# A change to a kernel

A Trainium2 kernel in raw Bass. Each change is traced through the code before it is run; then its result is given, and at the end why.

## The inputs

From the reference program:

~~~python
kernel_name = 'mk_macaron_d1_jaxref_r8_848dd0'
~~~

The reference program's inputs, by name, type and shape:

~~~text
L0_attn_x: float32 [8, 256, 128]
L0_attn_Wq: float32 [128, 128]
L0_attn_bq: float32 [128]
L0_attn_Wk: float32 [128, 32]
L0_attn_bk: float32 [32]
L0_attn_Wv: float32 [128, 32]
L0_attn_bv: float32 [32]
L0_attn_Wo: float32 [128, 128]
L0_attn_bo: float32 [128]
L0_ffn_Wqkv: float32 [6, 128, 3072]
L0_ffn_q_scale: float32 [6, 64]
L0_ffn_k_scale: float32 [6, 64]
L0_ffn_Wo: float32 [6, 1024, 128]
L0_ffn_ln_g: float32 [6, 128]
L0_ffn_ln_b: float32 [6, 128]
L0_ffn_W1: float32 [6, 128, 682]
L0_ffn_b1: float32 [6, 682]
L0_ffn_W2: float32 [6, 341, 128]
L0_ffn_b2: float32 [6, 128]
~~~

## The kernel

This version passes the check below. Parts that the changes do not touch are left out, as marked.

~~~python
from contextlib import ExitStack
import numpy as np
import concourse.bass as bass
from concourse import mybir
F32 = mybir.dt.float32
F32R = mybir.dt.float32r
BF16 = mybir.dt.bfloat16
ALU = mybir.AluOpType
ACT = mybir.ActivationFunctionType
AX_X = mybir.AxisListType.X
P = 128
DIM = 128
DEPTH = 6
HEADS = 16
DIM_HEAD = 64
HALF = DIM_HEAD // 2
WINDOW = 32
# ... lines 18 to 20 left out
M_HEADS = 16
M_GROUPS = 4
M_DIM = DIM // M_HEADS
M_REP = M_HEADS // M_GROUPS
B = 8
T = 256
TOKENS = B * T
TILES = T // P
GH = 4
PAIRS = GH * DIM_HEAD // P
GCOLS = GH * DIM_HEAD
# ... lines 32 to 34 left out
KEYS = 2 * WINDOW
BAND = P + WINDOW
KPAD = T + WINDOW
CHUNK = 512
CHUNKS = TOKENS // CHUNK
FFN_ROWS = [128, 128, DIM_INNER - 256]
FFN_BLOCKS = len(FFN_ROWS)
MASKED = -1.0e30
LN_EPS = 1e-5
INV_NORM_MAX = 1e12
SQ_SCALE = 2.0**16
ACT_SET = "natural_log_exp_and_others"
GELU_SET = "gelu_and_others"
# ... lines 48 to 53 stand in the diff
    inv_freq = f(1.0) / np.power(f(10000.0), half / f(DIM_HEAD))
    t = np.arange(T, dtype=f)
    angle = (t[:, None] * inv_freq[None, :]).astype(f)
    base = ((half + f(0.4 * DIM_HEAD)) / f(1.4 * DIM_HEAD)).astype(f)
    power = ((t - f(T // 2)) / f(WINDOW // 2)).astype(f)
    scale = np.power(base[None, :], power[:, None]).astype(f)
    cos, sin = np.cos(angle), np.sin(angle)
    for_qk = (scale * f(QK_SCALE), f(1.0) / scale)
    own = np.stack([np.concatenate([cos * s, cos * s], 1) for s in for_qk], 1)
    partner = np.stack([np.concatenate([-sin * s, sin * s], 1) for s in for_qk], 1)
    rows = np.stack([own, partner], 1).reshape(TILES, P, 2, 2, DIM_HEAD).transpose(1, 2, 0, 3, 4)
    return np.ascontiguousarray(rows.astype(f))
def window_mask():
    a = np.arange(P)[:, None, None] % WINDOW
    window = np.arange(2)[None, :, None] * (P // WINDOW) + np.arange(P)[:, None, None] // WINDOW
    k = np.arange(KEYS)[None, None, :]
    seen = (k >= a) & (k <= a + WINDOW) & ((window > 0) | (k >= WINDOW))
    return np.where(seen, 0.0, MASKED).astype(np.float32)
def middle_rotary():
    f = np.float32
    freq = np.exp(-(np.arange(0, M_DIM, 2, dtype=f) / f(M_DIM)) * np.log(f(10000.0))).astype(f)
    angle = (np.arange(T, dtype=f)[:, None] * freq).astype(f)
    d = np.arange(P) % M_DIM
    cos, sin = np.cos(angle)[:, d // 2].T, np.sin(angle)[:, d // 2].T
# ... lines 78 to 84 stand in the diff
        "centre": (np.eye(P) - 1.0 / P).astype(f),
        "average": np.full((P, P), 1.0 / P, f),
        "rotary": rotary_constants().reshape(P, -1),
# ... lines 88 to 93 stand in the diff
    out = io["out"]
    values = constants()
    const_dram = {n: nc.inline_tensor(v, name="const_" + n).ap() for n, v in values.items()}
    with ExitStack() as ctx:
        def sb(name, shape, dt=F32):
            return ctx.enter_context(nc.sbuf_tensor(name, shape, dt))
        def sem(name):
            return ctx.enter_context(nc.semaphore(name))
        ps_pair = [ctx.enter_context(nc.psum_tensor(f"ps_pair{i}", [P, 2, 512], F32)) for i in range(4)]
        bank = [ps_pair[i // 2][:, i % 2, :] for i in range(8)]
        m_out = bank[0].rearrange("p (a n) -> p a n", a=2)[:, :, 0:M_HEADS * (M_DIM + 1)].rearrange("p a (h d) -> p a h d", d=M_DIM + 1)
        cst = {n: sb("c_" + n, list(v.shape)) for n, v in values.items()}
        ident = cst["identity"]
        rot = cst["rotary"][:, :].rearrange("p (r a n) -> p r a n", r=2, a=TILES)
        ident_bf = sb("ident_bf", [P, P], BF16)
        mask_bf = sb("mask_bf", [P, 2, KEYS], BF16)
        causal_bf = sb("causal_bf", [P, P], BF16)
# ... lines 111 to 132 left out
        rotated = sb("rotated", [P, TILES * 2 * GCOLS])
        qk_norm = sb("qk_norm", [P, TILES * 2 * GCOLS])
# ... lines 135 to 154 left out
        m_w = sb("m_w", [P, 4, P])
        m_wk = sb("m_wk", [P, 2 * M_GROUPS * M_DIM])
        m_wo = sb("m_wo", [P, DIM])
        m_bo = sb("m_bo", [P, 1])
        m_brow = sb("m_brow", [1, 4, P])
        m_bin = sb("m_bin", [1, P + 2 * M_GROUPS * M_DIM])
# ... lines 161 to 174 stand in the diff
            "consts_loaded", "x_loaded", "consts_ready", "m_loaded",
            "w_qkv_loaded", "w_o_loaded", "w_scale_loaded", "w_ln_loaded", "w_1_loaded", "w_2_loaded",
            "x_turned", "x_kept", "out_summed", "out_turned", "out_kept", "out_stored",
            "w_rounded", "w_split", "xs_ready", "xs_split", "tables_ready",
            "qk_ready", "v_ready", "qk_turned", "s_ready", "pt_ready", "pv_ready", "y_ready",
            "squared", "v_saved", "qk_kept", "exped", "lookback_saved", "pt_saved", "sqsum_logged", "rnorm_ready", "out_saved",
            "rotated_parts", "sqsum_ready", "qk_normed", "x_updated", "max_ready", "shifted_scores", "sum_ready", "prec_ready",
# ... lines 182 to 189 stand in the diff
                   for f in ("ln_in", "ln_mid", "ln_out")}
        def final_before(stack):
            return stack + 1
        def each_unit(engine, stack, unit):
            U0, G0 = stack * UNITS, stack * DEPTH
            for u in range(3):
                unit(U0 + u, u, G0, u)
            with engine.Fori(3, B) as u:
                unit(U0 + u, u, G0, 3)
            with engine.Fori(1, DEPTH) as layer:
                for u in range(3):
# ... lines 201 to 206 stand in the diff
            return isinstance(u, int) and u < units
        def ln_tensor(pe, q, src, started):
            def centre(c):
                pe.wait_ge(started[0], started[1] + (c + 1 if started[2] else 0))
                if c >= 2:
                    pe.wait_ge(q["scaled"], c - 1)
                pe.matmul(bank[c % 2], cst["centre"][:, :], src[:, c * CHUNK:(c + 1) * CHUNK],
# ... lines 214 to 221 left out
        def ln_scalar(act, q):
# ... lines 223 to 227 left out
            def rstd(c):
                act.wait_ge(q["var"], c + 1)
                if c >= 2:
                    act.wait_ge(q["scaled"], c - 1)
                act.activation(ln_rstd[:, c % 2, :], bank[2], ACT.Ln, bias=eps_col[:, 0:1]).then_inc(q["logged"], 1)
                act.wait_ge(q["logged"], c + 1)
                act.activation(ln_rstd[:, c % 2, :], ln_rstd[:, c % 2, :], ACT.Exp, scale=-0.5).then_inc(q["rstd"], 1)
            return square, rstd
        def ln_vector(dve, q, dst):
            for c in range(CHUNKS):
                dve.wait_ge(q["rstd"], c + 1)
                nc.vector.tensor_tensor(dst[:, c * CHUNK:(c + 1) * CHUNK], bank[c % 2], ln_rstd[:, c % 2, :], ALU.mult).then_inc(q["scaled"], 1)
# ... lines 240 to 247 left out
        def _(sp):
            for n in values:
                sp.dma_start(cst[n][:, :], const_dram[n]).then_inc(s["consts_loaded"], 16)
            x_in = io["L0_attn_x"].rearrange("b (h p) d -> p (b h) d", p=P)
            sp.dma_start(by_token[:, :].rearrange("p (n d) -> p n d", d=DIM), x_in).then_inc(s["x_loaded"], 16)
            def load_layer(G, final):
# ... lines 254 to 261 left out
                if final is not None:
                    sp.wait_ge(s["y_ready"], 2 * G * B)
# ... lines 264 to 296 left out
        def _(pe):
# ... lines 298 to 302 left out
            def proj_qk(N, g, first):
                if not (first and g == 0):
                    pe.wait_ge(s["rotated_parts"], N)
                for tile in range(TILES):
                    mm = split_product(bank[tile], tile, slice(g * 3 * GCOLS, g * 3 * GCOLS + 2 * GCOLS))
                mm.then_inc(s["qk_ready"], 1)
            def proj_v(N, g, first):
# ... lines 310 to 313 left out
                for tile in range(TILES):
                    mm = split_product(bank[6][:, tile * GCOLS:(tile + 1) * GCOLS], tile,
                                       slice(g * 3 * GCOLS + 2 * GCOLS, (g + 1) * 3 * GCOLS))
                mm.then_inc(s["v_ready"], 1)
            def turn_qk(N, saved):
# ... lines 319 to 321 left out
                for pair in range(PAIRS):
                    for i in range(2):
                        for tile in range(TILES):
                            at = ((tile * 2 + i) * PAIRS + pair) * P
                            mm = pe.transpose(bank[4 + pair][:, (i * TILES + tile) * P:(i * TILES + tile + 1) * P], qk_norm[:, at:at + P], ident[:, :])
                mm.then_inc(s["qk_turned"], 1)
            def scores(N, g, first):
                if not (first and g == 1):
                    pe.wait_ge(s["shifted_scores"], N - 1)
                pe.matmul(bank[3].rearrange("p (f h k) -> p f h k", f=2, h=GH), ident_bf[:, :],
                          mask_bf[:, :, :].unsqueeze(2).broadcast_to((P, 2, GH, KEYS)), start=True, stop=False,
                          skip_group_check=True)
# ... lines 334 to 357 left out
            def attend(N, g, values):
# ... lines 359 to 361 left out
                for pair in range(PAIRS):
                    for hf in range(2):
                        for odd in range(2):
# ... lines 365 to 367 left out
                            if hf == 0:
                                mm = pe.matmul(to[:, 0:BAND], v, bandT[:, h, 0:BAND], start=True, stop=False, skip_group_check=True)
                            else:
                                mm = pe.matmul(to[:, P:T], v, bandT[:, h, BAND:BAND + P], start=False, stop=True, skip_group_check=True)
                mm.then_inc(s["pv_ready"], 1)
            def project_half(half, saved, turned):
# ... lines 374 to 376 left out
                for i in range(n):
                    c = half * n + i
                    mm = pe.matmul(bank[7][:, T:2 * T], wo[:, c, :], outT[:, c, :], start=(i == 0), stop=(i == n - 1))
# ... lines 380 to 388 left out
            def feed_gates(U, u, G, updated, turned):
# ... lines 390 to 394 left out
                for m, rows in enumerate(FFN_ROWS):
                    o = DIM_INNER + m * P
                    mm = pe.matmul(f_at[m][0:rows, :], w1[:, o:o + rows], f_norm[:, :], start=True, stop=True)
                mm.then_inc(s["f_gates"], 1)
            def feed_values(U):
                pe.wait_ge(s["f_gelued"], U - 1)
                for m, rows in enumerate(FFN_ROWS):
                    mm = pe.matmul(f_at[m][0:rows, :], w1[:, m * P:m * P + rows], f_norm[:, :], start=True, stop=True)
                mm.then_inc(s["f_values"], 1)
            def feed_down(U, u, G):
# ... lines 405 to 407 left out
                for m, rows in enumerate(FFN_ROWS):
                    mm = pe.matmul(f_at[0], w2[0:rows, m, :], f_h[0:rows, m, :], start=(m == 0), stop=(m == FFN_BLOCKS - 1))
                mm.then_inc(s["f_y"], 1)
            def stack_body(stack):
                def unit(U, u, G, lag):
                    feed = lag >= 2
                    first = lag == 0
                    for g in range(GROUPS):
                        N = U * GROUPS + g
                        stage = stages(g, lag)
                        if g == 0:
                            pe.wait_ge(s["xs_split"], U + stack + 1)
                        if old_weights(u, 1):
                            pe.wait_ge(s["w_split"], G * GROUPS + g + 1)
                        proj_qk(N, g, first)
                        if g == 3 and feed:
                            feed_gates(U, u, G, 2 * U - 1, N - 3)
                        if g == 2 and feed:
                            feed_variance(U)
                        if stage[1]:
                            turn_qk(N, stage[4])
                        if stage[4]:
                            attend(N, g, N)
                        if g == 0 and lag >= 2:
                            if not old_weights(u, 2):
                                pe.wait_ge(s["w_o_loaded"], (G + 1) * 16)
                            project_half(1, N - 4, N - 3)
                        if g == 1 and lag >= 3:
                            feed_down(U, u, G)
                        if g == 2 and lag >= 1:
                            if not old_weights(u, 1):
                                pe.wait_ge(s["w_o_loaded"], (G + 1) * 16)
                            project_half(0, N - 4, N - 3)
                        if g == 3 and feed:
                            feed_values(U)
                        proj_v(N, g, first)
                        if stage[1]:
                            scores(N, g, first)
                        if stage[3]:
                            read = None
                            if g == 0 and lag >= 2:
                                read = (s["x_updated"], 2 * U - 2)
                            elif g == 2 and lag >= 1:
                                read = (s["x_updated"], 2 * U - 1)
                            elif g == 3 and feed:
                                read = (s["f_mixed"], U - 1)
                            turn_probs(N, g, read)
                        if g == 1 and feed:
                            feed_centre(U, final_before(stack) + U - 2)
# ... lines 457 to 487 left out
            for c in range(CHUNKS):
                for i in range(4):
                    t = c * 4 + i
                    mm = pe.transpose(bank[4 + c][:, i * P:(i + 1) * P], by_token[:, t * P:(t + 1) * P], ident[:, :])
                mm.then_inc(s["x_turned"], 1)
            one_behind(*ln_tensor(pe, ln_sems["ln_in"], baseT, (s["x_kept"], 0, True)))
            pe.wait_ge(s["consts_ready"], 1)
            stack_body(0)
            one_behind(*ln_tensor(pe, ln_sems["ln_mid"], baseT, (s["out_summed"], 0, True)))
            pe.wait_ge(s["m_prepared"], 1)
            for i in range(4):
                mm = pe.matmul(bank[3][:, i:i + 1], m_brow[:, i, :], ones_row[:, 0:1], start=True, stop=True)
# ... lines 500 to 570 stand in the diff
                pe.wait_ge(s["out_summed"], CHUNKS + c + 1)
                for i in range(4):
                    t = c * 4 + i
                    mm = pe.transpose(bank[4 + c][:, i * P:(i + 1) * P], baseT[:, t * P:(t + 1) * P], ident[:, :])
                mm.then_inc(s["out_turned"], 1)
        @block.scalar
        def _(act):
            def copy_shifted(u):
                nc.scalar.copy(xs_hi[0:64, :], xT[0:64, bass.ds(u * T, T)])
                nc.scalar.copy(xs_hi[64:P, 1:T], xT[64:P, bass.ds(u * T, T - 1)]).then_inc(s["xs_ready"], 1)
            def keep_qk(N, g, first):
# ... lines 582 to 587 left out
                nc.scalar.copy(kblock[64:P, :, 1, WINDOW:KPAD], turned[64:P, :, T:2 * T]).then_inc(s["qk_kept"], 1)
            def save_out(N, g, projected):
# ... lines 590 to 593 left out
                nc.scalar.copy(outT[:, 2 * gp:2 * gp + 2, :].rearrange("p a t -> p (a t)"), bank[6]).then_inc(s["out_saved"], 1)
            def save_turned(N, used):
                act.wait_ge(s["pt_ready"], N - 2)
                if used is not None:
                    act.wait_ge(s["pv_ready"], used)
                nc.scalar.copy(bandT[:, :, P:BAND], bank[7][:, 0:P].rearrange("p (h q) -> p h q", h=GH)).then_inc(s["lookback_saved"], 1)
                nc.scalar.copy(bandT[:, :, 0:P], bank[4].rearrange("p (h q) -> p h q", h=GH))
                nc.scalar.copy(bandT[:, :, BAND:BAND + P], bank[5].rearrange("p (h q) -> p h q", h=GH)).then_inc(s["pt_saved"], 1)
            def exponentials(N, g):
                act.wait_ge(s["shifted_scores"], N - 1)
                own = probs[:, g % 2, :, :]
                nc.scalar.activation(own, own, ACT.Exp).then_inc(s["exped"], 1)
            def save_values(N, g):
                act.wait_ge(s["v_ready"], N + 1)
                nc.scalar.copy(vals[:, g, :, :].rearrange("p a n -> p (a n)"), bank[6]).then_inc(s["v_saved"], 1)
            def inverse_norms(N, first):
# ... lines 610 to 612 left out
                nc.scalar.activation(rnorm[:, :], sqsum[:, :], ACT.Ln, scale=SQ_SCALE).then_inc(s["sqsum_logged"], 1)
                act.wait_ge(s["sqsum_logged"], N + 1)
                nc.scalar.activation(rnorm[:, :], rnorm[:, :], ACT.Exp, scale=-0.5,
                                     bias=rnorm_col[:, 0:1]).then_inc(s["rnorm_ready"], 1)
            def round_weights(G, g):
# ... lines 618 to 620 left out
                nc.scalar.copy(w_hi[:, cols], wqkv[:, cols]).then_inc(s["w_rounded"], 1)
# ... lines 622 to 624 left out
            def feed_rstd(U):
                act.wait_ge(s["f_var"], U - 1)
                nc.scalar.activation(f_rstd[:, :], bank[2][:, T:2 * T], ACT.Ln, bias=eps_col[:, 0:1]).then_inc(s["f_logged"], 1)
                act.wait_ge(s["f_logged"], U - 1)
                nc.scalar.activation(f_rstd[:, :], f_rstd[:, :], ACT.Exp, scale=-0.5).then_inc(s["f_rstd_ready"], 1)
# ... lines 630 to 637 left out
            def unit(U, u, G, lag):
                feed = lag >= 2
                first = lag == 0
                new_layer = old_weights(u, 1)
                for g in range(GROUPS):
                    N = U * GROUPS + g
                    stage = stages(g, lag)
                    if new_layer and g == 0:
                        round_weights(G, 0)
                    act.wait_ge(s["qk_ready"], N + 1)
                    if not (first and g == 0):
                        act.wait_ge(s["sqsum_ready"], N)
                    nc.scalar.activation(squares[:, :].rearrange("p (a n) -> p a n", a=TILES), ps_pair[0][:, :, :],
                                         ACT.Square).then_inc(s["squared"], 1)
                    if new_layer and g < GROUPS - 1:
                        round_weights(G, g + 1)
                    if feed and g == 3:
                        feed_gelu(U, u, G)
                    if stage[1]:
                        keep_qk(N, g, first)
                    if stage[4]:
                        save_out(N, g, {0: 2 * U - 3, 2: 2 * U - 2}.get(g) if lag >= 2 else None)
                    if stage[2] and not (feed and g == 3):
                        exponentials(N, g)
                    if feed and g == 2:
                        feed_rstd(U)
                    if g < 3:
                        inverse_norms(N, first and g == 0)
                        if feed and g == 2:
                            nc.scalar.preload_act_table_set(GELU_SET)
                        save_values(N, g)
                    else:
                        if feed:
                            nc.scalar.preload_act_table_set(ACT_SET)
                        act.wait_ge(s["v_ready"], N + 1)
                        copy_shifted((u + 1) % B)
                        inverse_norms(N, False)
                        if feed:
                            exponentials(N, g)
                    if stage[3]:
                        save_turned(N, N - 3 if stage[4] else None)
                    if feed and g == 1:
                        feed_square(U)
            def stack_body(stack):
# ... lines 682 to 700 left out
                save_turned(N + 2, N - 1)
                save_out(N + 3, 3, None)
                feed_square(U + 1)
                feed_rstd(U + 1)
                feed_gelu(U + 1, 1, G)
            act.wait_ge(s["consts_ready"], 1)
            one_behind(*ln_scalar(act, ln_sems["ln_in"]))
# ... lines 708 to 743 stand in the diff
        def _(dve):
            def tables(G0):
                dve.wait_ge(s["w_scale_loaded"], G0 * 16 + 16)
                for n, tab in enumerate((tab_a, tab_b)):
                    last = nc.vector.tensor_tensor(tab[:, :, :], rot[:, n, :, :], qk_rows[:, n:n + 1, :].broadcast_to((P, TILES, 2 * DIM_HEAD)), ALU.mult)
                last.then_inc(s["tables_ready"], 1)
                dve.wait_ge(s["tables_ready"], G0 + 1)
            def split_weights(G):
                cols = slice(0, 3 * GCOLS)
                dve.wait_ge(s["w_rounded"], G * GROUPS + 1)
                nc.vector.tensor_tensor(w_lo[:, cols], wqkv[:, cols], w_hi[:, cols].bitcast(F32), ALU.subtract).then_inc(s["w_split"], 1)
            heads = "p (n h d) -> p n h d"
            def sum_exponentials(N, g, used):
# ... lines 757 to 759 left out
                nc.vector.tensor_reduce(psum_row[:, :], probs[:, g % 2, :, :], AX_X, ALU.add).then_inc(s["sum_ready"], 1)
# ... lines 761 to 764 left out
            def norm_qk(N, turned):
# ... lines 766 to 770 left out
                nc.vector.scalar_tensor_tensor(out=qk_norm[:, :].rearrange(by_head, d=DIM_HEAD),
                                               in0=rnorm[:, :].unsqueeze(2).broadcast_to((P, TILES * 2 * GH, DIM_HEAD)), scalar=INV_NORM_MAX,
                                               in1=rotated[:, :].rearrange(by_head, d=DIM_HEAD),
                                               op0=ALU.min, op1=ALU.mult).then_inc(s["qk_normed"], 1)
            def shift_scores(N, g, placed):
                dve.wait_ge(s["s_ready"], N)
                sc = bank[3].rearrange("p (i k) -> p i k", k=KEYS)
                nc.vector.tensor_reduce(nmax[:, :], sc, AX_X, ALU.max, negate=True).then_inc(s["max_ready"], 1)
# ... lines 779 to 781 left out
                nc.vector.tensor_tensor(probs[:, (g - 1) % 2, :, :], sc, nmax[:, :].unsqueeze(2).broadcast_to((P, 2 * GH, KEYS)),
                                        ALU.add).then_inc(s["shifted_scores"], 1)
            def update_x(count, u):
                dve.wait_ge(s["y_ready"], count)
                at = xT[:, bass.ds(u * T, T)]
                nc.vector.tensor_tensor(at, bank[7][:, T:2 * T], at, ALU.add).then_inc(s["x_updated"], 1)
# ... lines 788 to 790 left out
            def feed_scale(U, u, G):
# ... lines 792 to 794 left out
                nc.vector.scalar_tensor_tensor(out=f_norm[:, :], in0=bank[2][:, 0:T], scalar=ln_cols[:, 0:1], in1=f_rstd[:, :],
                                               op0=ALU.mult, op1=ALU.mult).then_inc(s["f_scaled"], 1)
                dve.wait_ge(s["f_scaled"], U - 1)
                nc.vector.tensor_scalar(f_norm[:, :], f_norm[:, :], ln_cols[:, 1:2], None, ALU.add).then_inc(s["f_normed"], 1)
# ... lines 799 to 814 left out
            def stack_body(stack):
                def unit(U, u, G, lag):
                    feed = lag >= 2
                    first = lag == 0
                    for g in range(GROUPS):
# ... lines 820 to 834 left out
                        for half in range(2):
                            own, partner = (slice(x * HALF, (x + 1) * HALF) for x in (half, 1 - half))
                            part = nc.vector.tensor_tensor(b4[:, :, :, own], qk[:, :, :, partner],
# ... lines 838 to 889 left out
            def add_half(stack):
                dve.wait_ge(s["f_x"], final_before(stack) + (stack + 1) * UNITS)
                for c in range(CHUNKS):
                    at = slice(c * CHUNK, (c + 1) * CHUNK)
                    nc.vector.scalar_tensor_tensor(out=baseT[:, at], in0=xT[:, at], scalar=0.5, in1=baseT[:, at],
                                                   op0=ALU.mult, op1=ALU.add).then_inc(s["out_summed"], 1)
# ... lines 896 to 911 left out
            ln_vector(dve, ln_sems["ln_in"], xT)
            dve.wait_ge(ln_sems["ln_in"]["scaled"], CHUNKS)
# ... lines 914 to 916 left out
            ln_vector(dve, ln_sems["ln_mid"], xT)
            dve.wait_ge(s["m_loaded"], 16 * 8)
            pairs = "p (n two) -> p n two"
            for to, frm in ((m_w[:, 1, :], m_w[:, 0, :]), (m_brow[:, 1, :], m_bin[:, 0:128])):
                t2, f2 = to.rearrange(pairs, two=2), frm.rearrange(pairs, two=2)
# ... lines 922 to 924 left out
            for rows, to, frm in ((P, m_w, m_wk[:, 0:32]), (1, m_brow, m_bin[:, 128:160])):
                for rep in range(M_REP):
                    t3 = to[:, 2, :].rearrange("p (g r d) -> p g r d", r=M_REP, d=M_DIM)[:, :, rep, :]
                    s3 = to[:, 3, :].rearrange("p (g r d) -> p g r d", r=M_REP, d=M_DIM)[:, :, rep, :]
                    f3 = frm.rearrange("p (g d) -> p g d", d=M_DIM)
                    nc.vector.tensor_copy(t3, f3)
# ... lines 931 to 989 stand in the diff
            stack_body(1)
            add_half(1)
            for c in range(CHUNKS):
                dve.wait_ge(s["out_turned"], c + 1)
                nc.vector.tensor_copy(by_token[:, c * CHUNK:(c + 1) * CHUNK], bank[4 + c]).then_inc(s["out_kept"], 1)
        @block.gpsimd
        def _(pool):
            def split_weights(G, g):
                cols = slice(g * 3 * GCOLS, (g + 1) * 3 * GCOLS)
# ... lines 999 to 1005 left out
            def place_probs(N, g, summed, used):
# ... lines 1007 to 1010 left out
                for j in range(P // WINDOW):
                    r = slice(j * WINDOW, (j + 1) * WINDOW)
                    to = nc.gpsimd.tensor_tensor(band[r, g % 2, :, j * WINDOW:j * WINDOW + KEYS], probs[r, g % 2, :, :],
                                                 prec[r, g % 2, :].unsqueeze(2).broadcast_to((WINDOW, 2 * GH, KEYS)), ALU.mult)
                to.then_inc(s["band_ready"], 1)
            def unit(stack, U, u, G, lag):
                new_layer = old_weights(u, 1)
                for g in range(GROUPS):
                    N = U * GROUPS + g
                    stage = stages(g, lag)
                    if stage[3]:
                        pool.wait_ge(s["band_ready"], N - 2)
                    if new_layer and g < GROUPS - 1:
                        split_weights(G, g + 1)
                    pool.wait_ge(s["rotated_parts"], N + 1)
                    if stage[1]:
                        pool.wait_ge(s["qk_normed"], N)
                    nc.gpsimd.tensor_tensor(rotated[:, :], rot_a[:, :], rot_b[:, :], ALU.add).then_inc(s["rotated_ready"], 1)
                    if g == GROUPS - 1:
                        pool.wait_ge(s["rotated_ready"], N + 1)
                        split_shifted(U + stack + 1, (u + 1) % B)
                        pool.wait_ge(s["xs_split"], U + stack + 2)
                    if stage[2]:
                        if new_layer and g < GROUPS - 1:
                            pool.wait_ge(s["w_split"], G * GROUPS + g + 2)
                        place_probs(N, g, N + 1, N - 3 if stage[4] else None)
# ... lines 1037 to 1059 left out
    for part in range(2):
# ... lines 1061 to 1077 left out
~~~

## The check

Each version is built for the chip and then run in the instruction-level simulator with its race detector on. The run must end, and the outputs must be finite and agree with the reference within bounds. A version can fail by a data race, a semaphore race, a deadlock, NaN or inf, wrong values, a read of memory that it has not written, or a refusal by the build. The simulator fills memory that was never written with NaN and refuses most reads of bytes that still belong to an earlier tile. The race detector takes semaphore waits and drains, with what follows from them, as order. Queue order serves between TensorE's matmuls and transposes, except in the row-tile case below; on another engine it does not order a compute instruction's write after an earlier compute instruction's read, whatever the distance. It also counts as data races, when nothing orders them, two engines on one PSUM bank and 32-partition quadrant, reads included; two matmuls from different row tiles of one tiling mode into one bank and quadrant; and two Pool instructions in which different Q7 cores both read or both write the same 16 partitions, the cores being counted from each operand's start partition. A wait on an engine's compute instruction covers its earlier compute instructions. Most reads of SBUF or PSUM bytes last written under another tensor's name are refused, padding included.

## Change 1, to the kernel above

~~~diff
--- before.py
+++ after.py
@@ -48,6 +48,9 @@
 LN2 = 0.6931471805599453
 M_CHUNK_HEADS = 4
 M_CHUNKS = M_HEADS // M_CHUNK_HEADS
+def chunk_heads(c):
+    first = c // 2 * 2
+    return [(first + b, c % 2 * 2 + j) for b in range(2) for j in range(2)]
 def rotary_constants():
     f = np.float32
     half = np.arange(0, DIM_HEAD, 2, dtype=f)
@@ -78,7 +81,8 @@
     return np.ascontiguousarray(np.stack([cos, np.where(d % 2 == 0, -1.0, 1.0)[:, None] * sin], 1).astype(f))
 def constants():
     f = np.float32
-    own_head = (np.arange(P)[:, None] // M_DIM == np.arange(M_HEADS)[None, :]).astype(f)
+    own_head = np.where(np.arange(P)[:, None] // M_DIM % M_REP == np.arange(M_REP)[None, :], M_DIM**-0.5, 0.0).astype(f)
+    own_group = (np.arange(P)[:, None] // (M_REP * M_DIM) == np.arange(M_GROUPS)[None, :]).astype(f)
     causal = np.where(np.arange(P)[None, :] <= np.arange(P)[:, None], 0.0, MASKED).astype(f)
     return {
         "identity": np.eye(P, dtype=f),
@@ -88,6 +92,7 @@
         "mask": window_mask().reshape(P, -1),
         "m_rotary": middle_rotary().reshape(P, -1),
         "own_head": own_head,
+        "own_group": own_group,
         "causal": causal,
     }
 def build_macaron(nc, io):
@@ -161,14 +166,15 @@
         ones_row = sb("ones_row", [1, T])
         m_h = sb("m_h", [P, T])
         m_rot = rot_a[:, :]
-        m_rope = sb("m_rope", [P, 2, T])
-        m_kblock = sb("m_kblock", [P, M_HEADS, T])
-        m_v = sb("m_v", [P, 2, M_GROUPS, M_DIM + 1])
+        m_rope = sb("m_rope", [P, 2, 2, T])
+        m_qblock = sb("m_qblock", [P, 2, M_GROUPS, T])
+        m_kblock = sb("m_kblock", [P, 2, M_REP, T])
+        m_v = sb("m_v", [P, 2, 2, M_GROUPS, M_DIM + 1])
         m_bcol = sb("m_bcol", [P, 4])
-        m_nmax = sb("m_nmax", [P, M_CHUNK_HEADS])
+        m_nmax = sb("m_nmax", [P, 2, M_CHUNK_HEADS])
         m_rec = sb("m_rec", [P, 2 * M_HEADS])
         m_e = [x[:, :].rearrange("p (h t) -> p h t", h=M_CHUNK_HEADS) for x in (rot_b, squares)]
-        m_pT = rotated[:, :].rearrange("p (k h q) -> p k h q", k=2, h=M_CHUNK_HEADS)
+        m_pT = [x[:, :].rearrange("p (k h q) -> p k h q", k=2, h=M_CHUNK_HEADS) for x in (rotated, qk_norm)]
         m_o = sb("m_o", [P, 2, DIM])
         m_oT = sb("m_oT", [P, T])
         s = {n: sem(n) for n in (
@@ -182,8 +188,8 @@
             "rotated_ready", "band_ready",
             "f_copied", "f_centred", "f_squared", "f_var", "f_logged", "f_rstd_ready", "f_scaled", "f_normed",
             "f_gates", "f_gelued", "f_values", "f_mixed", "f_y", "f_x",
-            "m_copied", "m_qk", "m_parts", "m_roped", "m_kblocked", "m_vdone", "m_vsaved",
-            "m_bturned", "m_bsaved", "m_scores", "m_maxed", "m_shifted", "m_exped", "m_recd",
+            "m_copied", "m_k", "m_q", "m_kparts", "m_qparts", "m_kroped", "m_qroped", "m_qblocked", "m_kblocked", "m_vdone", "m_vsaved",
+            "m_bturned", "m_bsaved", "m_scores", "m_maxed", "m_exped", "m_recd",
             "m_turned", "m_tsaved", "m_pv", "m_osaved", "m_oturned", "m_otsaved", "m_y", "m_x", "m_prepared",
         )}
         ln_sems = {f: {n: sem(f"{f}_{n}") for n in ("centred", "squared", "var", "logged", "rstd", "scaled")}
@@ -201,6 +207,14 @@
                     unit(U0 + layer * B + u, u, G0 + layer, 3)
                 with engine.Fori(3, B) as u:
                     unit(U0 + layer * B + u, u, G0 + layer, 3)
+        def each_sequence(engine, unit):
+            for u in range(2):
+                unit(u, u, u == 0, False)
+            with engine.Fori(1, B // 2 - 1) as pair:
+                for parity in range(2):
+                    unit(pair * 2 + parity, parity, False, False)
+            for u in range(B - 2, B):
+                unit(u, u % 2, False, u == B - 1)
         def stages(g, lag):
             return [lag >= 1 or g >= k for k in range(5)]
         def old_weights(u, units):
@@ -500,71 +514,123 @@
             mm.then_inc(s["m_bturned"], 1)
             pe.wait_ge(s["m_bsaved"], 1)
             pe.wait_ge(ln_sems["ln_mid"]["scaled"], CHUNKS)
-            def mid_unit(u):
-                C0 = u * 2 * M_CHUNKS
+            def m_project_k(u, first):
                 pe.wait_ge(s["m_copied"], u + 1)
-                for i in range(2):
-                    for v in range(2):
-                        mm = pe.matmul(bank[i][:, v * T:(v + 1) * T], m_w[:, 2 * i + v, :], m_h[:, :], start=True, stop=True)
-                mm.then_inc(s["m_qk"], 1)
-                pe.wait_ge(s["m_parts"], u + 1)
+                if isinstance(u, int) and 1 <= u <= 2:
+                    pe.wait_ge(s["m_qparts"], u)
+                elif not first:
+                    pe.wait_ge(s["m_x"], u - 2)
+                for v in range(2):
+                    mm = pe.matmul(bank[1][:, v * T:(v + 1) * T], m_w[:, 2 + v, :], m_h[:, :], start=True, stop=True)
+                mm.then_inc(s["m_k"], 1)
+            def m_project_v(u):
+                pe.wait_ge(s["m_kparts"], u + 1)
                 for hf in range(2):
                     to = bank[1][:, hf * 32:(hf + 1) * 32]
                     pe.matmul(to, m_h[:, hf * P:(hf + 1) * P], m_wk[:, 32:64], start=True, stop=False)
                     mm = pe.matmul(to, ones_row[:, 0:P], m_bin[:, 160:192], start=False, stop=True)
                 mm.then_inc(s["m_vdone"], 1)
-                def m_scores(i):
-                    hf, c = i // M_CHUNKS, i % M_CHUNKS
-                    nk = (hf + 1) * P
-                    t = ps_pair[1 + i % 2]
-                    if hf == 0:
-                        pe.wait_ge(s["m_kblocked"], u * M_CHUNKS + c + 1)
-                    if i >= 2:
-                        pe.wait_ge(s["m_shifted"], C0 + i - 1)
-                    for b in range(2):
-                        h = c * M_CHUNK_HEADS + 2 * b
-                        to = t[:, b, :].rearrange("p (h k) -> p h k", h=2)
-                        pe.matmul(to[:, :, 0:nk], m_rope[:, 0, hf * P:(hf + 1) * P], m_kblock[:, h:h + 2, 0:nk],
-                                  start=True, stop=False, skip_group_check=True)
-                        mm = pe.matmul(to[:, :, hf * P:nk], ident_bf[:, :], causal_bf[:, :].unsqueeze(1).broadcast_to((P, 2, P)),
-                                       start=False, stop=True, skip_group_check=True)
-                    mm.then_inc(s["m_scores"], 1)
-                def m_turn(i):
-                    hf, c = i // M_CHUNKS, i % M_CHUNKS
-                    pe.wait_ge(s["m_exped"], C0 + i + 1)
-                    if i >= 1:
-                        pe.wait_ge(s["m_tsaved"], C0 + i)
-                    for kb in range(hf + 1):
-                        for h in range(M_CHUNK_HEADS):
-                            mm = pe.transpose(ps_pair[3][:, kb, h * P:(h + 1) * P], m_e[i % 2][:, h, kb * P:(kb + 1) * P], ident[:, :])
-                    mm.then_inc(s["m_turned"], 1)
-                def m_attend(i):
-                    hf, c = i // M_CHUNKS, i % M_CHUNKS
-                    pe.wait_ge(s["m_tsaved"], C0 + i + 1)
-                    pe.wait_ge(s["m_vsaved"], u + 1)
-                    for h in range(M_CHUNK_HEADS):
-                        head = c * M_CHUNK_HEADS + h
-                        gr = head // M_REP
-                        for kb in range(hf + 1):
-                            mm = pe.matmul(m_out[:, hf, head, :], m_pT[:, kb, h, :], m_v[:, kb, gr, :], start=(kb == 0), stop=(kb == hf))
-                    mm.then_inc(s["m_pv"], 1)
-                for i in range(2 * M_CHUNKS + 2):
-                    if i < 2 * M_CHUNKS:
-                        m_scores(i)
-                    if 1 <= i <= 2 * M_CHUNKS:
-                        m_turn(i - 1)
-                    if i >= 2:
-                        m_attend(i - 2)
+            def m_project_q(u):
+                pe.wait_ge(s["m_vsaved"], u + 1)
+                for v in range(2):
+                    mm = pe.matmul(bank[1][:, v * T:(v + 1) * T], m_w[:, v, :], m_h[:, :], start=True, stop=True)
+                mm.then_inc(s["m_q"], 1)
+            def m_turn_out(u, q_read):
                 pe.wait_ge(s["m_osaved"], u + 1)
+                if q_read is not None:
+                    pe.wait_ge(s["m_qparts"], q_read)
                 for hf in range(2):
                     mm = pe.transpose(bank[1][:, hf * P:(hf + 1) * P], m_o[:, hf, :], ident[:, :])
                 mm.then_inc(s["m_oturned"], 1)
+            def m_project_out(u):
                 pe.wait_ge(s["m_otsaved"], u + 1)
                 pe.matmul(bank[1][:, T:2 * T], m_wo[:, :], m_oT[:, :], start=True, stop=True).then_inc(s["m_y"], 1)
-            mid_unit(0)
-            with pe.Fori(1, B) as u:
-                pe.wait_ge(s["m_x"], u)
-                mid_unit(u)
+            def m_attend_head(n, u, parity, i, first):
+                blocks = i // M_CHUNKS + 1
+                h, kb = n // blocks, n % blocks
+                g, r = chunk_heads(i % M_CHUNKS)[h]
+                mm = pe.matmul(m_out[:, blocks - 1, g * M_REP + r, :], m_pT[i % 2][:, kb, h, :], m_v[:, parity, kb, g, :],
+                               start=(kb == 0), stop=(kb == blocks - 1), skip_group_check=True)
+                if n == M_CHUNK_HEADS * blocks - 1:
+                    mm.then_inc(s["m_pv"], 1)
+            def m_scores(u, parity, i, first, between):
+                K = u * 2 * M_CHUNKS + i
+                hf, c = i // M_CHUNKS, i % M_CHUNKS
+                nk = (hf + 1) * P
+                t = ps_pair[1 + i % 2]
+                if i == 0:
+                    pe.wait_ge(s["m_qblocked"], u + 1)
+                    pe.wait_ge(s["m_kblocked"], u + 1)
+                if not first or i >= 2:
+                    pe.wait_ge(s["m_exped"], K - 1)
+                heads = chunk_heads(c)
+                early = between is not None and between[2] >= M_CHUNKS
+                if early:
+                    pe.wait_ge(s["m_tsaved"], K - 2)
+                for h, (g, r) in enumerate(heads):
+                    to = t[:, h // 2, h % 2 * T:h % 2 * T + nk]
+                    pe.matmul(to, m_qblock[:, parity, g, hf * P:(hf + 1) * P], m_kblock[:, parity, r, 0:nk],
+                              start=True, stop=False, skip_group_check=True)
+                    mm = pe.matmul(to[:, hf * P:nk], ident_bf[:, :], causal_bf[:, :], start=False, stop=True, skip_group_check=True)
+                    if early:
+                        m_attend_head(h, *between)
+                mm.then_inc(s["m_scores"], 1)
+            def m_turn(u, i, first, between):
+                K = u * 2 * M_CHUNKS + i
+                pe.wait_ge(s["m_exped"], K + 1)
+                if not first or i >= 1:
+                    pe.wait_ge(s["m_tsaved"], K)
+                n = 0
+                if between is not None:
+                    early = between[2] >= M_CHUNKS
+                    if between[2] == 0:
+                        pe.wait_ge(s["m_vsaved"], between[0] + 1)
+                        if not between[3]:
+                            pe.wait_ge(s["m_osaved"], between[0])
+                    n = M_CHUNK_HEADS if early else 0
+                for kb in range(i // M_CHUNKS + 1):
+                    for h in range(M_CHUNK_HEADS):
+                        mm = pe.transpose(ps_pair[3][:, kb, h * P:(h + 1) * P], m_e[i % 2][:, h, kb * P:(kb + 1) * P], ident[:, :])
+                        if between is not None and kb == 0:
+                            m_attend_head(n + h, *between)
+                mm.then_inc(s["m_turned"], 1)
+            def mid_unit(u, parity, first, last):
+                n = 2 * M_CHUNKS
+                for i in range(n):
+                    if i >= 3:
+                        between = (u, parity, i - 3, first)
+                    else:
+                        between = None if first else (u - 1, 1 - parity, n - 3 + i, False)
+                    m_scores(u, parity, i, first, between)
+                    if i >= 1:
+                        m_turn(u, i - 1, first, between)
+                    elif not first:
+                        m_turn(u - 1, n - 1, False, between)
+                    if i == 1 and not last:
+                        m_project_k(u + 1, False)
+                    if i == 2 and not last:
+                        m_project_v(u + 1)
+                    if i == 3 and not last:
+                        m_project_q(u + 1)
+                    if i == 4 and not first:
+                        m_turn_out(u - 1, None if last else u + 2)
+                    if i == 5 and not first:
+                        m_project_out(u - 1)
+            m_project_k(0, True)
+            m_project_v(0)
+            m_project_q(0)
+            each_sequence(pe, mid_unit)
+            u, n = B - 1, 2 * M_CHUNKS
+            pe.wait_ge(s["m_tsaved"], u * n + n - 2)
+            for h in range(M_CHUNK_HEADS):
+                m_attend_head(h, u, u % 2, n - 3, False)
+            m_turn(u, n - 1, False, (u, u % 2, n - 3, False))
+            for i in (n - 2, n - 1):
+                pe.wait_ge(s["m_tsaved"], u * n + i + 1)
+                for h in range(2 * M_CHUNK_HEADS):
+                    m_attend_head(h, u, u % 2, i, False)
+            m_turn_out(u, None)
+            m_project_out(u)
             one_behind(*ln_tensor(pe, ln_sems["ln_out"], baseT, (s["m_x"], B, False)))
             stack_body(1)
             for c in range(CHUNKS):
@@ -708,36 +774,57 @@
             stack_body(0)
             nc.scalar.preload_act_table_set(ACT_SET)
             one_behind(*ln_scalar(act, ln_sems["ln_mid"]))
-            def mid_unit(u):
-                C0 = u * 2 * M_CHUNKS
-                act.wait_ge(ln_sems["ln_mid"]["scaled"], CHUNKS)
+            def m_copy(u, first):
+                if not first:
+                    act.wait_ge(s["m_q"], u)
                 nc.scalar.copy(m_h[:, :], xT[:, bass.ds(u * T, T)]).then_inc(s["m_copied"], 1)
+            def m_save_values(u, parity):
                 act.wait_ge(s["m_vdone"], u + 1)
-                nc.scalar.copy(m_v[:, :, :, 0:M_DIM].rearrange("p a g d -> p (a g) d"),
+                nc.scalar.copy(m_v[:, parity, :, :, 0:M_DIM].rearrange("p a g d -> p (a g) d"),
                                bank[1][:, 0:64].rearrange("p (n d) -> p n d", d=M_DIM)).then_inc(s["m_vsaved"], 1)
-                def exponentials(i):
-                    nk = (i // M_CHUNKS + 1) * P
-                    act.wait_ge(s["m_shifted"], C0 + i + 1)
-                    nc.scalar.activation(m_e[i % 2][:, :, 0:nk], m_e[i % 2][:, :, 0:nk], ACT.Exp,
-                                         scale=float(1.0 / np.sqrt(M_DIM))).then_inc(s["m_exped"], 1)
-                def save_turned(i):
-                    hf = i // M_CHUNKS
-                    act.wait_ge(s["m_turned"], C0 + i + 1)
-                    if i >= 1:
-                        act.wait_ge(s["m_pv"], C0 + i)
-                    nc.scalar.copy(m_pT[:, 0:hf + 1, :, :].rearrange("p k h q -> p k (h q)"),
-                                   ps_pair[3][:, 0:hf + 1, :]).then_inc(s["m_tsaved"], 1)
-                for i in range(2 * M_CHUNKS + 1):
-                    if i < 2 * M_CHUNKS:
-                        exponentials(i)
-                    if i >= 1:
-                        save_turned(i - 1)
+            def m_exponentials(u, i, first):
+                K = u * 2 * M_CHUNKS + i
+                nk = (i // M_CHUNKS + 1) * P
+                act.wait_ge(s["m_maxed"], K + 1)
+                if not first or i >= 2:
+                    act.wait_ge(s["m_turned"], K - 1)
+                for h in range(M_CHUNK_HEADS):
+                    e = nc.scalar.activation(m_e[i % 2][:, h, 0:nk], ps_pair[1 + i % 2][:, h // 2, h % 2 * T:h % 2 * T + nk],
+                                             ACT.Exp, bias=m_nmax[:, i % 2, h:h + 1])
+                e.then_inc(s["m_exped"], 1)
+            def m_save_turned(u, i, first):
+                K = u * 2 * M_CHUNKS + i
+                hf = i // M_CHUNKS
+                act.wait_ge(s["m_turned"], K + 1)
+                if not first or i >= 2:
+                    act.wait_ge(s["m_pv"], K - 1)
+                nc.scalar.copy(m_pT[i % 2][:, 0:hf + 1, :, :].rearrange("p k h q -> p k (h q)"),
+                               ps_pair[3][:, 0:hf + 1, :]).then_inc(s["m_tsaved"], 1)
+            def m_save_out(u):
                 act.wait_ge(s["m_oturned"], u + 1)
                 nc.scalar.copy(m_oT[:, :], bank[1][:, 0:T]).then_inc(s["m_otsaved"], 1)
-            mid_unit(0)
-            with act.Fori(1, B) as u:
-                act.wait_ge(s["m_x"], u)
-                mid_unit(u)
+            def mid_unit(u, parity, first, last):
+                n = 2 * M_CHUNKS
+                for i in range(n):
+                    if i == 0 and not last:
+                        m_copy(u + 1, False)
+                    m_exponentials(u, i, first)
+                    if i >= 1:
+                        m_save_turned(u, i - 1, first)
+                    elif not first:
+                        m_save_turned(u - 1, n - 1, False)
+                    if i == 2 and not last:
+                        m_save_values(u + 1, 1 - parity)
+                    if i == 4 and not first:
+                        m_save_out(u - 1)
+            act.wait_ge(ln_sems["ln_mid"]["scaled"], CHUNKS)
+            act.wait_ge(s["m_prepared"], 1)
+            m_copy(0, True)
+            m_save_values(0, 0)
+            each_sequence(act, mid_unit)
+            u = B - 1
+            m_save_turned(u, 2 * M_CHUNKS - 1, False)
+            m_save_out(u)
             one_behind(*ln_scalar(act, ln_sems["ln_out"]))
             stack_body(1)
         @block.vector
@@ -931,59 +1018,72 @@
                     for a in range(2):
                         last = nc.vector.tensor_copy(s3.rearrange("p g (n two) -> p g n two", two=2)[:, :, :, a],
                                                      f3.rearrange("p g (n two) -> p g n two", two=2)[:, :, :, 1 - a])
-            nc.vector.memset(m_v[:, :, :, M_DIM:M_DIM + 1], 1.0)
+            nc.vector.memset(m_v[:, :, :, :, M_DIM:M_DIM + 1], 1.0)
             last.then_inc(s["m_prepared"], 1)
             dve.wait_ge(s["m_bturned"], 1)
             nc.vector.tensor_copy(m_bcol[:, :], bank[3][:, 0:4]).then_inc(s["m_bsaved"], 1)
             dve.wait_ge(s["m_bsaved"], 1)
-            def mid_unit(u):
-                C0 = u * 2 * M_CHUNKS
-                dve.wait_ge(s["m_qk"], u + 1)
-                for i in range(2):
-                    for v in range(2):
-                        n = 2 * i + v
-                        part = nc.vector.scalar_tensor_tensor(out=m_rot[:, n * T:(n + 1) * T], in0=bank[i][:, v * T:(v + 1) * T],
-                                                              scalar=m_bcol[:, n:n + 1], in1=cst["m_rotary"][:, v * T:(v + 1) * T],
-                                                              op0=ALU.add, op1=ALU.mult)
-                part.then_inc(s["m_parts"], 1)
-                dve.wait_ge(s["m_parts"], u + 1)
+            def m_rotate(u, parity, i, name):
+                dve.wait_ge(s["m_" + name], u + 1)
+                for v in range(2):
+                    n = 2 * i + v
+                    part = nc.vector.scalar_tensor_tensor(out=m_rot[:, n * T:(n + 1) * T], in0=bank[1][:, v * T:(v + 1) * T],
+                                                          scalar=m_bcol[:, n:n + 1], in1=cst["m_rotary"][:, v * T:(v + 1) * T],
+                                                          op0=ALU.add, op1=ALU.mult)
+                part.then_inc(s["m_" + name + "parts"], 1)
+                dve.wait_ge(s["m_" + name + "parts"], u + 1)
                 parts = m_rot.rearrange("p (i v t) -> p i v t", i=2, v=2)
-                nc.vector.tensor_tensor(m_rope[:, :, :], parts[:, :, 0, :], parts[:, :, 1, :], ALU.add).then_inc(s["m_roped"], 1)
-                dve.wait_ge(s["m_roped"], u + 1)
-                def keys_by_head(c):
-                    heads = slice(c * M_CHUNK_HEADS, (c + 1) * M_CHUNK_HEADS)
-                    nc.vector.tensor_tensor(m_kblock[:, heads, :], m_rope[:, 1:2, :].broadcast_to((P, M_CHUNK_HEADS, T)),
-                                            cst["own_head"][:, heads].unsqueeze(2).broadcast_to((P, M_CHUNK_HEADS, T)),
-                                            ALU.mult).then_inc(s["m_kblocked"], 1)
-                keys_by_head(0)
-                for i in range(2 * M_CHUNKS):
-                    nk = (i // M_CHUNKS + 1) * P
-                    if i + 1 < M_CHUNKS:
-                        keys_by_head(i + 1)
-                    dve.wait_ge(s["m_scores"], C0 + i + 1)
-                    sc = ps_pair[1 + i % 2][:, :, :].rearrange("p a (h k) -> p (a h) k", h=2)[:, :, 0:nk]
-                    if i >= 1:
-                        dve.wait_ge(s["m_shifted"], C0 + i)
-                    nc.vector.tensor_reduce(m_nmax[:, :], sc, AX_X, ALU.max, negate=True).then_inc(s["m_maxed"], 1)
-                    dve.wait_ge(s["m_maxed"], C0 + i + 1)
-                    if i >= 2:
-                        dve.wait_ge(s["m_turned"], C0 + i - 1)
-                    nc.vector.tensor_tensor(m_e[i % 2][:, :, 0:nk], sc, m_nmax[:, :].unsqueeze(2).broadcast_to((P, M_CHUNK_HEADS, nk)),
-                                            ALU.add).then_inc(s["m_shifted"], 1)
-                dve.wait_ge(s["m_pv"], C0 + 2 * M_CHUNKS)
+                nc.vector.tensor_tensor(m_rope[:, parity, i, :], parts[:, i, 0, :], parts[:, i, 1, :], ALU.add).then_inc(s["m_" + name + "roped"], 1)
+            def m_keys_by_head(u, parity):
+                dve.wait_ge(s["m_kroped"], u + 1)
+                nc.vector.tensor_tensor(m_kblock[:, parity, :, :], m_rope[:, parity, 1:2, :].broadcast_to((P, M_REP, T)),
+                                        cst["own_head"][:, :].unsqueeze(2).broadcast_to((P, M_REP, T)), ALU.mult).then_inc(s["m_kblocked"], 1)
+            def m_queries_by_group(u, parity):
+                dve.wait_ge(s["m_qroped"], u + 1)
+                nc.vector.tensor_tensor(m_qblock[:, parity, :, :], m_rope[:, parity, 0:1, :].broadcast_to((P, M_GROUPS, T)),
+                                        cst["own_group"][:, :].unsqueeze(2).broadcast_to((P, M_GROUPS, T)), ALU.mult).then_inc(s["m_qblocked"], 1)
+            def m_maxima(u, i):
+                K = u * 2 * M_CHUNKS + i
+                dve.wait_ge(s["m_scores"], K + 1)
+                sc = ps_pair[1 + i % 2][:, :, :].rearrange("p a (h k) -> p (a h) k", h=2)[:, :, 0:(i // M_CHUNKS + 1) * P]
+                nc.vector.tensor_reduce(m_nmax[:, i % 2, :], sc, AX_X, ALU.max, negate=True).then_inc(s["m_maxed"], 1)
+            def m_outputs(u, first):
+                dve.wait_ge(s["m_pv"], (u + 1) * 2 * M_CHUNKS)
                 nc.vector.reciprocal(m_rec[:, :].rearrange("p (a h) -> p a h", a=2), m_out[:, :, :, M_DIM]).then_inc(s["m_recd"], 1)
+                if not first:
+                    dve.wait_ge(s["m_oturned"], u)
                 dve.wait_ge(s["m_recd"], u + 1)
                 for hf in range(2):
                     o = nc.vector.tensor_tensor(m_o[:, hf, :].rearrange("p (h d) -> p h d", d=M_DIM), m_out[:, hf, :, 0:M_DIM],
                                                 m_rec[:, hf * M_HEADS:(hf + 1) * M_HEADS].unsqueeze(2).broadcast_to((P, M_HEADS, M_DIM)), ALU.mult)
                 o.then_inc(s["m_osaved"], 1)
+            def m_add(u):
                 dve.wait_ge(s["m_y"], u + 1)
                 at = baseT[:, bass.ds(u * T, T)]
                 nc.vector.scalar_tensor_tensor(out=at, in0=bank[1][:, T:2 * T], scalar=m_bo[:, 0:1], in1=at,
                                                op0=ALU.add, op1=ALU.add).then_inc(s["m_x"], 1)
-            mid_unit(0)
-            with dve.Fori(1, B) as u:
-                mid_unit(u)
+            def mid_unit(u, parity, first, last):
+                for i in range(2 * M_CHUNKS):
+                    m_maxima(u, i)
+                    if i == 1 and not last:
+                        m_rotate(u + 1, 1 - parity, 1, "k")
+                    if i == 2 and not first:
+                        m_outputs(u - 1, isinstance(u, int) and u == 1)
+                    if i == 2 and not last:
+                        m_keys_by_head(u + 1, 1 - parity)
+                    if i == 5 and not first:
+                        m_add(u - 1)
+                    if i == 3 and not last:
+                        m_rotate(u + 1, 1 - parity, 0, "q")
+                    if i == 4 and not last:
+                        m_queries_by_group(u + 1, 1 - parity)
+            m_rotate(0, 0, 1, "k")
+            m_keys_by_head(0, 0)
+            m_rotate(0, 0, 0, "q")
+            m_queries_by_group(0, 0)
+            each_sequence(dve, mid_unit)
+            m_outputs(B - 1, False)
+            m_add(B - 1)
             ln_vector(dve, ln_sems["ln_out"], xT)
             dve.wait_ge(ln_sems["ln_out"]["scaled"], CHUNKS)
             dve.sem_inc(s["f_x"], 1)
~~~

### Trace

1. Hunks in order.
 - `chunk_heads(c)` gives (group, rep) pairs.
 - `own_head` becomes [P,4] with the 1/sqrt(8) scale, and `own_group` [P,4] is new.
 - SBUF: `m_rope` and `m_v` gain parity, `m_qblock` is new, `m_kblock` shrinks, `m_nmax` doubles, `m_pT` is `rotated`/`qk_norm`.
 - Semaphores: four names go, seven come.
 - `each_sequence`: units 0, 1, a Fori over pairs, then 6 and 7.
 - PE: bank 1 for all projections and outputs, pairs 1/2 for scores, pair 3 for transposes, bank 0 for `m_out`.
 - ACT: `m_h`, `m_v`, exponentials straight from PSUM, `m_pT`, `m_oT`.
 - DVE: rotations, blocks, maxima, outputs, add.

2. Mathematics. Chunks 0 to 3 give groups {0,1} reps {0,1}, groups {0,1} reps {2,3}, groups {2,3} reps {0,1}, groups {2,3} reps {2,3}: 16 distinct heads. `own_group` keeps partitions p//32 == g and `own_head` keeps p//8 % 4 == r, so their product keeps head 4g+r. The scale moves from Exp into the keys, before the maximum. Output goes to `g * M_REP + r`, with values of group g. Values agree.

3. Space and operands. `m_kblock` goes from 16384 to 8192 B, `m_qblock` adds 8192, `m_rope` adds 2048, `m_v` 288, `m_nmax` 16, and the constants drop 32. Growth is about 2.3 KB; the total cannot be formed. Semaphores grow by three. `m_v[:, parity, :, :, 0:8]` merges (a g) since the a step is 36 = 4*9. The bias `m_nmax[:, i % 2, h:h+1]` is [P,1], and the reduce merges (a h) with steps 512 and 256. All are legal. The wait on `consts_loaded` is left out, so its count for the extra constant is not shown.

4. Loop coverage. Fori(1, 3) with two parities gives units 2 to 5; then 6 and 7. Parity equals u%2 throughout, and `last` is true only for 7.

5. Do accumulation bits survive interleaving? In chunks 4 to 7, `n // blocks, n % blocks` puts kb 0 and kb 1 of a head next to each other among bank 0 matmuls. Scores and transposes between them use other banks. The Trainium skill's PSUM page says a starting matmul clears its own bank's bits, not data, so finished heads stay. In a score bank, head 0 receives its mask before head 1 starts. Closed.

6. Attend counts. Early chunks run n=0..3 in scores and 4..7 in turn, where n==7 increments `m_pv`; chunks 0 to 3 run n=0..3. At scores i, `m_tsaved >= K-2` covers index K-3, exactly the attended chunk. Turn waits at least K-1 in those terms. The tail: chunk 61 waits 62, then turn 63 carries its second half, and chunks 62, 63 wait 63, 64. Right.

7. Ping-pong buffers. Scores K wait `m_exped >= K-1`, so exp K-2 has read the pair, and maxima K-2 preceded it by `m_maxed`. Exp K waits `m_turned >= K-1` for `m_e`. Save K waits `m_pv >= K-1` for `m_pT`, and turn K waits `m_tsaved >= K` for pair 3. `m_nmax` slot reuse at K+2 follows scores K+2, which followed exp K. The two pairs keep ACT and DVE on separate banks.

8. Bank 1, unit 0. Prologue: k, `m_kparts` 1, v, `m_vsaved` 1, q. Inside unit 0, k(1) waits `m_qparts` 1. In unit 1, k(2) waits `m_qparts` 2, and turn_out(0) waits `m_qparts` 3, emitted at i=3. In unit 2, k(3) waits `m_x >= 1`, from `m_add(0)` at unit 1, i=5, after q(2) was rotated at i=3. In unit 6, k(7) waits `m_x` 5, likewise after q(6).

9. Does turn_out(6), with `q_read` None, collide with `m_add(5)` reading bank 1? It waits `m_osaved` 7. DVE issues outputs(6) at unit 7, i=2, after the add at unit 6, i=5, and after q(7); a wait covers earlier DVE instructions. turn_out(7) waits `m_osaved` 8, after `m_add(6)`. Both close.

10. Bank 0 and `m_rec`. Chunk 0 of unit u waits `m_osaved >= u`, meaning outputs(u-1) read everything. The reciprocal for u rewrites `m_rec` after `m_pv` 8(u+1), whose matmuls followed that `m_osaved`, so the write after read is ordered through PE. `m_o` is rewritten after `m_oturned >= u`.

11. Parity buffers. `m_v[1-parity]` is written in unit u at i=2 after `m_vdone` u+2; PE issues that projection after turn(1), which holds the last attend of u-1. `m_kblock` and `m_qblock` for u+1 are written after maxima of unit u, hence after all scores of u-1. `m_rope` reuse follows `m_k`/`m_q`, which sit behind PE's waits on both blocked counts. Rewriting `m_rot` follows DVE's own waits on `m_kroped` and `m_qroped`. `m_h` for u+1 waits `m_q >= u+1`, and `m_oT` waits `m_oturned`, after the previous projection on PE.

12. Is the ones column ready, given `last.then_inc` sits on a copy before the memset? PE reads it only after `m_kblocked`, a later DVE instruction. ACT touches columns 0..7 only. Ordered.

13. First reuse of aliases. ACT's first write into `rot_b`, `squares` or `rotated` follows `m_maxed`, with DVE past stack 0's consumption of Pool's sum. `qk_norm` follows `m_turned`, so PE's transposes are finished. Bank 2 and bank 3 follow `ln_mid` and `m_bsaved`.

14. Deadlock, unit u. i=0: ACT copies (`m_q` done), exp 0, then saves chunk 7 after turned 8u and pv 8u-2, both from PE's i=0 pass. i=1: k, DVE rotates. i=2: DVE issues maxima 2 before waiting for `m_pv` 8u; PE's turn(1) needs exp 1 and save 0 only. i=3: turn(2) needs `m_vsaved` u+1 and `m_osaved` u, both reachable; q waits `m_vsaved` u+2. i=4: turn_out waits `m_qparts` u+2, and ACT issues exp 4 and save 3 before save_out. i=5: scores 5, turn 4, then the output projection on `m_otsaved` u; DVE adds. No cycle. Tail: ACT's last save needs turned 64 and pv 62, both given by the tail turn.

15. Weighing. No fault was met. The riskiest new access is turn_out in the last unit with no explicit wait for bank 1's readers; `pe.wait_ge(s["m_osaved"], u + 1)` closes it. Residual risk lies in the unprinted constant wait and total SBUF. The forecast is a pass.

Verdict before the run: it passes the check (chance of passing: 87 in 100).

### Result

The version passed the check.

## Why change 1 passed

A near version deadlocked:

~~~text
DeadlockException: Deadlock detected!
simulate(): machine quiescent with 27 timeline(s) still parked — deadlock:
  core 0 I-10794: parked on SemWait { wait: SyncWait { sync_type: semaphore, id: 162, ant_name: Some("m_k"), wait_mode: sem_ge_imm, wait_value: Some(3), wait_reg: None }, receive_overhead_ns: 7 }
  core 0 I-12763: parked on SemWait { wait: SyncWait { sync_type: semaphore, id: 118, ant_name: Some("xs_ready"), wait_mode: sem_ge_imm, wait_value: Some(50), wait_reg: None }, receive_overhead_ns: 35 }
[cut]
~~~

From that version to this one:

~~~diff
--- before.py
+++ after.py
@@ -517,8 +517,8 @@
             def m_project_k(u, first):
                 pe.wait_ge(s["m_copied"], u + 1)
-                if first is None:
+                if isinstance(u, int) and 1 <= u <= 2:
                     pe.wait_ge(s["m_qparts"], u)
                 elif not first:
-                    pe.wait_ge(s["m_x"], u - 1)
+                    pe.wait_ge(s["m_x"], u - 2)
                 for v in range(2):
                     mm = pe.matmul(bank[1][:, v * T:(v + 1) * T], m_w[:, 2 + v, :], m_h[:, :], start=True, stop=True)
@@ -568,14 +568,11 @@
                 if early:
                     pe.wait_ge(s["m_tsaved"], K - 2)
-                for j in range(2):
-                    for b in range(2):
-                        g, r = heads[2 * b + j]
-                        pe.matmul(t[:, b, j * T:j * T + nk], m_qblock[:, parity, g, hf * P:(hf + 1) * P],
-                                  m_kblock[:, parity, r, 0:nk], start=True, stop=False, skip_group_check=True)
-                        if early:
-                            m_attend_head(2 * j + b, *between)
-                for b in range(2):
-                    mm = pe.matmul(t[:, b, :].rearrange("p (h k) -> p h k", h=2)[:, :, hf * P:nk], ident_bf[:, :],
-                                   causal_bf[:, :].unsqueeze(1).broadcast_to((P, 2, P)), start=False, stop=True, skip_group_check=True)
+                for h, (g, r) in enumerate(heads):
+                    to = t[:, h // 2, h % 2 * T:h % 2 * T + nk]
+                    pe.matmul(to, m_qblock[:, parity, g, hf * P:(hf + 1) * P], m_kblock[:, parity, r, 0:nk],
+                              start=True, stop=False, skip_group_check=True)
+                    mm = pe.matmul(to[:, hf * P:nk], ident_bf[:, :], causal_bf[:, :], start=False, stop=True, skip_group_check=True)
+                    if early:
+                        m_attend_head(h, *between)
                 mm.then_inc(s["m_scores"], 1)
             def m_turn(u, i, first, between):
@@ -611,5 +608,5 @@
                         m_turn(u - 1, n - 1, False, between)
                     if i == 1 and not last:
-                        m_project_k(u + 1, None if first else False)
+                        m_project_k(u + 1, False)
                     if i == 2 and not last:
                         m_project_v(u + 1)
~~~

The riskiest place is PE's wait in front of each key projection into bank 1. Unit u calls `m_project_k(u + 1, False)` at i == 1, while `m_add(u - 1)` and its `m_project_out(u - 1)` come only at i == 5 of the same unit. So PE may ask only for adds of earlier units. `pe.wait_ge(s["m_x"], u - 2)` does that: k(3), issued in unit 2, asks for 1, which `m_add(0)` gave in unit 1. For k(1) and k(2) `pe.wait_ge(s["m_qparts"], u)` asks for 1 and 2, given by the rotations of q(0) in the prologue and q(1) in unit 0.

The near version asked for `m_x` at `u - 1` in every call after unit 0, whose call passed `None`. In unit 1, k(2) then needed `m_x` 1. That needs `m_y` 1 from `m_project_out(0)`, queued on PE behind the same wait. The message fits: I-10794 is parked on `m_k` reaching 3, the wait of DVE's k rotation for sequence 2. The park on `xs_ready` 50 is likely a later waiter of stack 1. The diff also changes the score loop, which neither adds nor drops a wait and so plays no part in this deadlock. That hunk matters for the values: the near version started both heads of a bank before one shared mask matmul, where by the rule in step 5 the second start clears the first head's bits. The run hung and does not show this.

The deciding rule comes from the code: one engine's stream cannot pass a wait that needs its own later instruction. The weaker count still protects bank 1, since DVE rotates q(u - 1) before `m_add(u - 3)`.

On a chip. No chip run of this version is shown, and a pass in the simulator leaves that open.

The trace in hindsight. The forecast was right. Steps 8 and 14 decided it: step 8 gives the counts, k(3) on `m_x >= 1` and k(7) on 5, and step 14 finds no cycle. Step 14 passes i=1 with "k, DVE rotates", so the point where the near version hung is carried by step 8 alone. Step 15 picks turn_out in the last unit as riskiest; the near run points to the key projection's wait instead. The result settles step 3's open SBUF total and the unprinted `consts_loaded` count for this check. Step 13 partly rested on left-out lines of stack 0.

To carry over. When a software-pipelined sequence reuses one PSUM bank across units, place each wait's count beside the unit and trip that give it, and confirm that the giver does not depend on an instruction queued behind the wait, starting with the first unit after the special case.
